# Layer norm, causal attention and sine-modulated feed-forward with residual sum

A Trainium2 kernel in raw Bass for eight cores, and a series of changes to it. Each change is traced through the code, then its result is given.

Each of eight cores handles two sequences of 2048 tokens in sixteen groups of 256, and a Python loop over slots appends instructions to one queue per engine. In each of the first 512 slots `f1` issues one 128-feature block of the first feed-forward matmul with its sine, a Relu follows one slot later into one of twelve `rb` buffers, and `f2` accumulates the second matmul into the four `psO` banks several slots behind. Layer norm, the Q/K/V projections, and the logits, exponential and weighted sum of each 128-query tile are placed ahead of the loop or at fixed slots, mostly by `plan_ln`, `plan_tile` and `plan_att`, and those whose output is in PSUM take the two `psA` banks in turn. Order across engines comes only from semaphore tokens: `mark` increments an engine's semaphore, `Landing` counts a DMA's 16, and `after` adds a wait unless an equal or larger value was already passed.

## The reference

~~~python
import numpy as np
import jax
import jax.numpy as jnp
def _softmax(x, axis=-1):
    return jax.nn.softmax(x, axis=axis)
def _gelu(x):
    return jax.nn.gelu(x, approximate=True)
def _silu(x):
    return jax.nn.silu(x)
def _sigmoid(x):
    return jax.nn.sigmoid(x)
def _layernorm(x, axis=-1, eps=1e-5):
    m = jnp.mean(x, axis=axis, keepdims=True)
    v = jnp.var(x, axis=axis, keepdims=True)
    return (x - m) / jnp.sqrt(v + eps)
def _scatter_add(tgt, idx, src, axis=0):
    return tgt.at[idx].add(src)
def _segment_sum(src, seg, n):
    return jax.ops.segment_sum(src, seg, n)
kernel_name = 'mk_prb_d1_jaxref_1024_3d6b6d'
def setup_inputs(seed: int = 0):
    np.random.seed(seed)
    _w = jnp.asarray
    def _L0_attn_setup():
        import jax, jax.numpy as jnp
        import numpy as np
        D_K = 128
        key = jax.random.key(seed)
        ks = jax.random.split(key, 5)
        B, T, D = (4, 2048, 1024)
        scale = 0.02
        return {'x': jax.random.normal(ks[0], (B, T, D), dtype=jnp.float32), 'Wq': jax.random.normal(ks[1], (D, D_K), dtype=jnp.float32) * scale, 'Wk': jax.random.normal(ks[2], (D, D_K), dtype=jnp.float32) * scale, 'Wv': jax.random.normal(ks[3], (D, D_K), dtype=jnp.float32) * scale, 'Wo': jax.random.normal(ks[4], (D_K, D), dtype=jnp.float32) * scale}
    _L0_attn_in = _L0_attn_setup()
    def _L0_ffn_setup():
        import jax, jax.numpy as jnp
        import numpy as np
        B, S, D_MODEL, D_FF = (4, 2048, 1024, 4096)
        def _quantum_transform(hidden, theta, w_real, w_imag):
            imag = w_imag * jnp.sin(theta + hidden * 0.1)
            quantum_phase = jnp.cos(theta) * w_real + jnp.sin(theta) * w_imag
            return hidden + quantum_phase * imag * 0.1
        key = jax.random.key(seed)
        ks = jax.random.split(key, 8)
        return {'x': jax.random.normal(ks[0], (B, S, D_MODEL), dtype=jnp.float32), 'W1': jax.random.normal(ks[1], (D_MODEL, D_FF), dtype=jnp.float32) * (1.0 / np.sqrt(D_MODEL)), 'b1': jnp.zeros((D_FF,), dtype=jnp.float32), 'quantum_phases': jax.random.normal(ks[2], (D_FF,), dtype=jnp.float32) * (2.0 * np.pi), 'quantum_weights_real': jax.random.normal(ks[3], (D_FF,), dtype=jnp.float32) * 0.1, 'quantum_weights_imag': jax.random.normal(ks[4], (D_FF,), dtype=jnp.float32) * 0.1, 'W2': jax.random.normal(ks[5], (D_FF, D_MODEL), dtype=jnp.float32) * (1.0 / np.sqrt(D_FF)), 'b2': jnp.zeros((D_MODEL,), dtype=jnp.float32)}
    _L0_ffn_in = _L0_ffn_setup()
    _d = {
        "L0_attn_x": _L0_attn_in["x"],
        "L0_attn_Wq": _L0_attn_in["Wq"],
        "L0_attn_Wk": _L0_attn_in["Wk"],
        "L0_attn_Wv": _L0_attn_in["Wv"],
        "L0_attn_Wo": _L0_attn_in["Wo"],
        "L0_ffn_W1": _L0_ffn_in["W1"],
        "L0_ffn_b1": _L0_ffn_in["b1"],
        "L0_ffn_quantum_phases": _L0_ffn_in["quantum_phases"],
        "L0_ffn_quantum_weights_real": _L0_ffn_in["quantum_weights_real"],
        "L0_ffn_quantum_weights_imag": _L0_ffn_in["quantum_weights_imag"],
        "L0_ffn_W2": _L0_ffn_in["W2"],
        "L0_ffn_b2": _L0_ffn_in["b2"],
    }
    _x0 = _d["L0_attn_x"]
    _d["L0_attn_x"] = jax.random.normal(jax.random.fold_in(jax.random.key(seed), 1), (16, 2048, 1024), dtype=_x0.dtype)
    del _x0
    return _d
def reference(L0_attn_x, L0_attn_Wq, L0_attn_Wk, L0_attn_Wv, L0_attn_Wo, L0_ffn_W1, L0_ffn_b1, L0_ffn_quantum_phases, L0_ffn_quantum_weights_real, L0_ffn_quantum_weights_imag, L0_ffn_W2, L0_ffn_b2):
    def _L0_attn_ref(x, Wq, Wk, Wv, Wo):
        import jax, jax.numpy as jnp
        import numpy as np
        D_K = 128
        Q = x @ Wq
        K = x @ Wk
        V = x @ Wv
        d_k = Q.shape[-1]
        logits = jnp.einsum('bqd,bkd->bqk', Q, K) * d_k ** (-0.5)
        T = logits.shape[-1]
        causal = jnp.triu(jnp.ones((T, T), dtype=bool), k=1)
        logits = jnp.where(causal, -jnp.inf, logits)
        attn = jax.nn.softmax(logits, axis=-1)
        out = jnp.einsum('bqk,bkd->bqd', attn, V)
        return out @ Wo
    def _L0_ffn_ref(x, W1, b1, quantum_phases, quantum_weights_real, quantum_weights_imag, W2, b2):
        import jax, jax.numpy as jnp
        import numpy as np
        B, S, D_MODEL, D_FF = (4, 2048, 1024, 4096)
        def _quantum_transform(hidden, theta, w_real, w_imag):
            imag = w_imag * jnp.sin(theta + hidden * 0.1)
            quantum_phase = jnp.cos(theta) * w_real + jnp.sin(theta) * w_imag
            return hidden + quantum_phase * imag * 0.1
        hidden = jnp.einsum('bsd,df->bsf', x, W1) + b1
        q = _quantum_transform(hidden, quantum_phases, quantum_weights_real, quantum_weights_imag)
        act = jax.nn.relu(q)
        return jnp.einsum('bsf,fd->bsd', act, W2) + b2
    x = L0_attn_x
    xn = _layernorm(x, axis=-1)
    x = x + _L0_attn_ref(xn, L0_attn_Wq, L0_attn_Wk, L0_attn_Wv, L0_attn_Wo) + _L0_ffn_ref(xn, L0_ffn_W1, L0_ffn_b1, L0_ffn_quantum_phases, L0_ffn_quantum_weights_real, L0_ffn_quantum_weights_imag, L0_ffn_W2, L0_ffn_b2)
    return x
~~~

## The kernel

This version passes the check below.

~~~python
import math
import numpy as np
import ml_dtypes
from contextlib import ExitStack
import concourse.bass as bass
import concourse.mybir as mybir
from concourse.bass_utils import run_bass_kernel_spmd
F32 = mybir.dt.float32
BF16 = mybir.dt.bfloat16
AF = mybir.ActivationFunctionType
ALU = mybir.AluOpType
AX = mybir.AxisListType
NCORE = 8
T = 2048
D = 1024
DK = 128
DFF = 4096
NSEQ = 2
NTOK = NSEQ * T
NCD = D // 128
NCF = DFF // 128
GT = 256
NG = NTOK // GT
GPS = T // GT
QSCALE = float(DK) ** -0.5
LNEPS = 1e-5
LAG = 5
NRB = 12
XBAR = 4
WARM = 140
RELU_ACT = 16
HEAD = 2
NWIDE = 6
PIECES = (1,) * 20 + (2,) * 6
NPIECE = len(PIECES)
FIRST = [sum(PIECES[:p]) for p in range(NPIECE)]
PIECE_OF = [p for p in range(NPIECE) for _ in range(PIECES[p])]
MAGIC = 1.5 * 2.0 ** 23
PI_HI = 3.140625
PI_LO = math.pi - PI_HI
class Queue:
    def __init__(self, sem):
        self.sem = sem
        self.count = 0
        self.items = []
        self.passed = {}
    def after(self, *tokens):
        for tok in tokens:
            if tok is None:
                continue
            sem, value = tok
            if self.passed.get(sem.name, 0) >= value:
                continue
            self.passed[sem.name] = value
            self.items.append(lambda e, sem=sem, value=value: e.wait_ge(sem, value))
    def do(self, fn):
        self.items.append(fn)
    def mark(self, fn):
        self.count += 1
        self.items.append(lambda e: fn(e).then_inc(self.sem, 1))
        return (self.sem, self.count)
    def run(self, engine):
        for fn in self.items:
            fn(engine)
class Landing:
    def __init__(self, sem):
        self.sem = sem
        self.n = 0
    def start(self, queue, fn):
        self.n += 16
        queue.do(lambda e: fn(e).then_inc(self.sem, 16))
        return (self.sem, self.n)
def build_nc():
    nc = bass.Bass("TRN2", target_bir_lowering=False)
    def dram(name, shape, dt=F32, kind="ExternalInput"):
        return nc.dram_tensor(name, shape, dt, kind=kind).ap()
    x_in = dram("x", [NTOK, D])
    w1 = dram("w1", [D * DFF])
    w2 = dram("w2", [DFF * D])
    wqkv = dram("wqkv", [128, 3 * NCD * DK])
    wo = dram("wo", [DK, D])
    fpar = dram("fpar", [128, 4 * NCF + 8])
    b2rep = dram("b2rep", [128, D])
    maskd = dram("maskd", [128, 128], BF16)
    idn = dram("idn", [128, 128], BF16)
    out = dram("out", [NTOK, D], kind="ExternalOutput")
    with ExitStack() as ctx:
        def sbuf(name, shape, dt=F32):
            return ctx.enter_context(nc.sbuf_tensor(name, shape, dt))
        def psum(name, shape, dt=F32):
            return ctx.enter_context(nc.psum_tensor(name, shape, dt))
        def sem(name):
            return ctx.enter_context(nc.semaphore(name))
        W1_sb = sbuf("W1_sb", [128, NCD * DFF], BF16)
        W2_sb = sbuf("W2_sb", [128, NCF * D], BF16)
        Wqkv_sb = sbuf("Wqkv_sb", [128, 3 * NCD * DK], BF16)
        Wq_sb, Wk_sb, Wv_sb = (Wqkv_sb[:, i * NCD * DK:(i + 1) * NCD * DK]
                               for i in range(3))
        Wo_sb = sbuf("Wo_sb", [128, D], BF16)
        fp_sb = sbuf("fp_sb", [128, 4 * NCF + 8])
        fc_sb = fp_sb[:, 4 * NCF:4 * NCF + 8]
        Rp_sb = sbuf("Rp_sb", [128, NCF])
        ph_sb = sbuf("ph_sb", [128, NCF])
        idn_sb = sbuf("idn_sb", [128, 128], BF16)
        mask_sb = sbuf("mask_sb", [128, 128], BF16)
        X = [sbuf(f"X{i}", [128, D]) for i in range(5)]
        xn_tm = sbuf("xn_tm", [128, D], BF16)
        xn = [sbuf(f"xn{i}", [128, NCD * GT], BF16) for i in range(3)]
        Q_fm = sbuf("Q_fm", [128, GT], BF16)
        K_fm = sbuf("K_fm", [128, T], BF16)
        V_tm = sbuf("V_tm", [128, T], BF16)
        lg = sbuf("lg", [128, T])
        pr = sbuf("pr", [128, T], BF16)
        pT = sbuf("pT", [128, T], BF16)
        diag = sbuf("diag", [128, 128], BF16)
        o_fm = [sbuf(f"o_fm{i}", [128, GT], BF16) for i in range(2)]
        rb = [sbuf(f"rb{i}", [128, GT], BF16) for i in range(NRB)]
        ss = [sbuf(f"ss{i}", [128, GT], BF16) for i in range(2)]
        u2 = [sbuf(f"u2{i}", [128, GT]) for i in range(2)]
        bn = [sbuf(f"bn{i}", [128, 12]) for i in range(2)]
        mv = [sbuf(f"mv{i}", [128, 2]) for i in range(2)]
        rs = [sbuf(f"rs{i}", [128, 2]) for i in range(2)]
        mx = sbuf("mx", [128, 8])
        sm = [sbuf(f"sm{i}", [128, 2]) for i in range(2)]
        psO = [psum(f"psO{i}", [128, 512]) for i in range(4)]
        psW = [psum(f"psW{i}", [128, 512]) for i in range(2)]
        psA = [psum(f"psA{i}", [128, 512]) for i in range(2)]
        pe = Queue(sem("s_pe"))
        dve = Queue(sem("s_dve"))
        act = Queue(sem("s_act"))
        pool = Queue(sem("s_pool"))
        sp = Queue(sem("s_sp"))
        land = lambda name: Landing(sem(name))
        l_const = land("l_const")
        l_idn = land("l_idn")
        l_mask = land("l_mask")
        l_b2 = [land(f"l_b2_{i}") for i in range(5)]
        l_w1 = [land(f"l_w1_{i}") for i in range(NPIECE)]
        l_w2 = [land(f"l_w2_{i}") for i in range(NPIECE)]
        l_wqkv = land("l_wqkv")
        l_xt = land("l_xt")
        l_pt = land("l_pt")
        l_wo = land("l_wo")
        l_x = [land(f"l_x{i}") for i in range(5)]
        l_h = [land(f"l_h{i}") for i in range(4)]
        l_o = [[land(f"l_o{i}{h}") for h in range(2)] for i in range(5)]
        t_x = {}
        def load_x(tile, buf, *free):
            sp.after(*free)
            t_x[tile] = l_x[buf].start(sp, lambda e: e.dma_start(
                X[buf][:], x_in[tile * 128:(tile + 1) * 128, :]))
        t_const = l_const.start(sp, lambda e: e.dma_start(fp_sb[:], fpar))
        t_idn = l_idn.start(act, lambda e: e.dma_start(idn_sb[:], idn))
        t_half = {}
        for tile in range(4):
            t_half[tile] = l_h[tile].start(sp, lambda e, tile=tile: e.dma_start(
                X[tile][:, 0:512], x_in[tile * 128:(tile + 1) * 128, 0:512]))
            t_x[tile] = l_x[tile].start(act, lambda e, tile=tile: e.dma_start(
                X[tile][:, 512:D], x_in[tile * 128:(tile + 1) * 128, 512:D]))
        t_mask = l_mask.start(sp, lambda e: e.dma_start(mask_sb[:], maskd))
        t_w1, t_w2 = {}, {}
        def load_w1(p):
            cols = NCD * PIECES[p] * 128
            src = w1[FIRST[p] * 128 * D:FIRST[p] * 128 * D + 128 * cols].rearrange(
                "(p c) -> p c", p=128)
            dst = W1_sb[:, FIRST[p] * D:FIRST[p] * D + cols]
            t_w1[p] = l_w1[p].start(pool, lambda e: e.dma_start(dst, src))
        def load_w2(p):
            cols = PIECES[p] * D
            src = w2[FIRST[p] * 128 * D:FIRST[p] * 128 * D + 128 * cols].rearrange(
                "(p c) -> p c", p=128)
            dst = W2_sb[:, FIRST[p] * D:FIRST[p] * D + cols]
            t_w2[p] = l_w2[p].start(pool, lambda e: e.dma_start(dst, src))
        def w1_block(c, k):
            p = PIECE_OF[c]
            at = FIRST[p] * D + (k * PIECES[p] + c - FIRST[p]) * 128
            return W1_sb[:, at:at + 128]
        t_ones = dve.mark(lambda e: e.memset(diag[:], 1.0))
        pe.after(t_ones)
        def idle_work(n):
            for _ in range(n):
                pe.do(lambda e: e.matmul(psO[3][:, 0:128], diag[:], diag[:], start=True,
                                         stop=True, skip_group_check=True))
        idle_work(WARM)
        b1c = fp_sb[:, 0:NCF]
        thc = fp_sb[:, NCF:2 * NCF]
        wrc = fp_sb[:, 2 * NCF:3 * NCF]
        wic = fp_sb[:, 3 * NCF:4 * NCF]
        tmp = [lg[:, i * NCF:(i + 1) * NCF] for i in range(6)]
        act.do(lambda e: e.preload_act_table_set("trig_and_small"))
        def angles():
            dve.after(t_const)
            k0 = dve.mark(lambda e: e.tensor_scalar(
                tmp[0], thc, 1.0 / math.pi, MAGIC, ALU.mult, ALU.add))
            dve.after(k0)
            k1 = dve.mark(lambda e: e.tensor_scalar(
                tmp[0], tmp[0], MAGIC, None, ALU.subtract))
            dve.after(k1)
            k2 = dve.mark(lambda e: e.scalar_tensor_tensor(
                tmp[1], tmp[0], -PI_HI, thc, ALU.mult, ALU.add))
            dve.after(k2)
            k3 = dve.mark(lambda e: e.scalar_tensor_tensor(
                tmp[1], tmp[0], -PI_LO, tmp[1], ALU.mult, ALU.add))
            act.after(k3)
            act.do(lambda e: e.activation(tmp[2], tmp[1], AF.Sin))
            t_sc = act.mark(lambda e: e.activation(
                tmp[3], tmp[1], AF.Sin, bias=fc_sb[:, 0:1]))
            return t_sc
        def phases(t_sc):
            dve.after(t_sc)
            k4 = dve.mark(lambda e: e.tensor_tensor(tmp[4], tmp[3], wrc, ALU.mult))
            k5 = dve.mark(lambda e: e.tensor_tensor(tmp[5], tmp[2], wic, ALU.mult))
            dve.after(k5)
            k6 = dve.mark(lambda e: e.tensor_tensor(tmp[4], tmp[4], tmp[5], ALU.add))
            dve.after(k6)
            t_rp = dve.mark(lambda e: e.scalar_tensor_tensor(
                Rp_sb[:], tmp[4], 0.1, wic, ALU.mult, ALU.mult))
            t_ph = dve.mark(lambda e: e.scalar_tensor_tensor(
                ph_sb[:], b1c, 0.1, tmp[1], ALU.mult, ALU.add))
            return t_rp, t_ph
        bank_no = [0]
        bank_free = [None, None]
        def take_bank():
            b = bank_no[0] % 2
            bank_no[0] += 1
            return b, bank_free[b]
        t_xn = {}
        xn_buf = [g % 3 for g in range(NG)]
        t_tm_free = {}
        f1_done = {}
        ln_ix = [0]
        def ln_stats(tile, buf):
            i = ln_ix[0] % 2
            ln_ix[0] += 1
            dve.after(t_half.get(tile, t_x[tile]))
            dve.do(lambda e: e.bn_stats(bn[i][:, 0:6], X[buf][:, 0:512]))
            dve.after(t_x[tile])
            t = dve.mark(lambda e: e.bn_stats(bn[i][:, 6:12], X[buf][:, 512:1024]))
            dve.after(t)
            t = dve.mark(lambda e: e.bn_aggr(mv[i][:], bn[i][:]))
            pool.after(t)
            t = pool.mark(lambda e: e.tensor_scalar(
                rs[i][:, 0:1], mv[i][:, 1:2], LNEPS, None, ALU.add))
            pool.after(t, t_const)
            t = pool.mark(lambda e: e.tensor_tensor(
                rs[i][:, 1:2], rs[i][:, 0:1], fc_sb[:, 1:2], ALU.pow))
            return i, t
        def ln_norm(buf, st, tm, tm_key):
            i, t = st
            dve.after(t, t_tm_free.get(tm_key))
            return dve.mark(lambda e: e.tensor_scalar(
                tm, X[buf][:], mv[i][:, 0:1], rs[i][:, 1:2],
                ALU.subtract, ALU.mult))
        def ln_transpose(tile, tm, tm_key, t_norm, copier):
            g, tt = divmod(tile, 2)
            b, free = take_bank()
            ps = psA[b][:].bitcast(BF16)
            pe.after(t_norm, t_idn, free)
            for k in range(NCD):
                fn = lambda e, k=k: e.transpose(
                    ps[:, k * 128:(k + 1) * 128], tm[:, k * 128:(k + 1) * 128],
                    idn_sb[:])
                if k < NCD - 1:
                    pe.do(fn)
            t = pe.mark(fn)
            t_tm_free[tm_key] = t
            copier.after(t, f1_done[g - 3] if g >= 3 else None)
            dst = xn[xn_buf[g]][:].rearrange("p (k n) -> p k n", k=NCD)[
                :, :, tt * 128:(tt + 1) * 128]
            src = ps.rearrange("p (k n) -> p k n", k=NCD)
            t_xn[g, tt] = bank_free[b] = copier.mark(
                (lambda e: e.copy(dst, src)) if copier is act else
                (lambda e: e.tensor_copy(dst, src)))
        def ln_move(tile, t_norm):
            g, tt = divmod(tile, 2)
            dst = xn[xn_buf[g]][:].rearrange("p (k n) -> p k n", k=NCD)[
                :, :, tt * 128:(tt + 1) * 128]
            sp.after(t_norm, f1_done[g - 3] if g >= 3 else None)
            t_xn[g, tt] = t_tm_free["tm"] = l_xt.start(
                sp, lambda e: e.dma_start_transpose(dst, xn_tm[:]))
        t_q, t_k, t_v = {}, {}, {}
        def qk(g):
            b, free = take_bank()
            xg = xn[xn_buf[g]]
            pe.after(t_xn[g, 0], t_xn[g, 1], t_wqkv, free)
            for col, w in ((0, Wq_sb), (GT, Wk_sb)):
                for k in range(NCD):
                    fn = lambda e, k=k, col=col, w=w: e.matmul(
                        psA[b][:, col:col + GT], w[:, k * DK:(k + 1) * DK],
                        xg[:, k * GT:(k + 1) * GT], start=(k == 0),
                        stop=(k == NCD - 1), skip_group_check=True)
                    if col == 0 or k < NCD - 1:
                        pe.do(fn)
            t = pe.mark(fn)
            pos = (g % GPS) * GT
            act.after(t)
            t_q[g] = act.mark(lambda e: e.activation(
                Q_fm[:], psA[b][:, 0:GT], AF.Copy, scale=QSCALE))
            t_k[g] = bank_free[b] = act.mark(lambda e: e.copy(
                K_fm[:, pos:pos + GT], psA[b][:, GT:2 * GT]))
        def vv(g):
            b, free = take_bank()
            xg = xn[xn_buf[g]]
            pe.after(t_wqkv, free)
            for tt in range(2):
                for k in range(NCD):
                    fn = lambda e, k=k, tt=tt: e.matmul(
                        psA[b][:, tt * 128:(tt + 1) * 128],
                        xg[:, k * GT + tt * 128:k * GT + (tt + 1) * 128],
                        Wv_sb[:, k * DK:(k + 1) * DK], start=(k == 0),
                        stop=(k == NCD - 1), skip_group_check=True)
                    if tt == 0 or k < NCD - 1:
                        pe.do(fn)
            t = pe.mark(fn)
            pos = (g % GPS) * GT
            act.after(t)
            t_v[g] = bank_free[b] = act.mark(lambda e: e.copy(
                V_tm[:, pos:pos + GT], psA[b][:, 0:GT]))
        state = {"exp": None, "pt": None, "pv": None}
        t_max, t_exp, t_diag, t_pt, t_o = {}, {}, {}, {}, {}
        wo_done = {}
        seg_w = lambda J, si: min((J % 16 + 1) * 128 - si * 512, 512)
        n_seg = lambda J: (J % 16) // 4 + 1
        def logits(J, si):
            g, half = divmod(J, 2)
            w = seg_w(J, si)
            last = si == n_seg(J) - 1
            b, free = take_bank()
            pe.after(t_q[g], t_k[g], t_mask, t_idn, free)
            fn = lambda e: e.matmul(
                psA[b][:, 0:w], Q_fm[:, half * 128:(half + 1) * 128],
                K_fm[:, si * 512:si * 512 + w], start=True, stop=not last,
                skip_group_check=True)
            if last:
                pe.do(fn)
                fn = lambda e: e.matmul(
                    psA[b][:, w - 128:w], idn_sb[:], mask_sb[:], start=False,
                    stop=True, skip_group_check=True)
            t = pe.mark(fn)
            dve.after(t, state["exp"])
            t = dve.mark(lambda e: e.tensor_scalar(
                lg[:, si * 512:si * 512 + w], psA[b][:, 0:w], 1.0, None,
                ALU.mult, ALU.max, accum_out=mx[:, si:si + 1]))
            bank_free[b] = t
            if last:
                dve.after(t)
                t_max[J] = dve.mark(lambda e: e.tensor_reduce(
                    mx[:, 4:5], mx[:, 0:si + 1], AX.X, ALU.max, negate=True))
        def expo(J):
            n = (J % 16 + 1) * 128
            act.do(lambda e: e.preload_act_table_set("exp_and_others"))
            act.after(t_max[J], state["pt"])
            state["exp"] = t_exp[J] = act.mark(lambda e: e.activation(
                pr[:, 0:n], lg[:, 0:n], AF.Exp, bias=mx[:, 4:5],
                accum_out=sm[J % 2][:, 0:1]))
            act.do(lambda e: e.preload_act_table_set("trig_and_small"))
            dve.after(t_exp[J])
            t = dve.mark(lambda e: e.reciprocal(sm[J % 2][:, 1:2], sm[J % 2][:, 0:1]))
            if J >= 2 * (XBAR - 1):
                dve.after(t)
                state["exp"] = t_diag[J] = dve.mark(lambda e: e.tensor_scalar(
                    pr[:, 0:n], pr[:, 0:n], sm[J % 2][:, 1:2], None, ALU.mult))
                return
            dve.after(t, state["pt"])
            t_diag[J] = dve.mark(lambda e: e.tensor_scalar(
                diag[:], idn_sb[:], sm[J % 2][:, 1:2], None, ALU.mult))
        def probs_move(J):
            n = (J % 16 + 1) * 128
            dst = pT[:, 0:n].rearrange("p (c q) -> p c q", q=128)
            sp.after(t_diag[J], state["pv"])
            state["pt"] = t_pt[J, n_seg(J) - 1] = l_pt.start(
                sp, lambda e: e.dma_start_transpose(dst, pr[:, 0:n]))
        def probs_t(J, si):
            w = seg_w(J, si)
            b, free = take_bank()
            pe.after(t_diag[J], free)
            for c in range(w // 128):
                fn = lambda e, c=c: e.matmul(
                    psA[b][:, c * 128:(c + 1) * 128],
                    pr[:, si * 512 + c * 128:si * 512 + (c + 1) * 128],
                    diag[:], start=True, stop=True, skip_group_check=True)
                if c < w // 128 - 1:
                    pe.do(fn)
            state["pt"] = t = pe.mark(fn)
            act.after(t)
            t_pt[J, si] = bank_free[b] = act.mark(lambda e: e.copy(
                pT[:, si * 512:si * 512 + w], psA[b][:, 0:w]))
        def weighted(J):
            g, half = divmod(J, 2)
            qi = J % 16
            b, free = take_bank()
            pe.after(t_pt[J, n_seg(J) - 1], t_v[g], free)
            for c in range(qi + 1):
                fn = lambda e, c=c: e.matmul(
                    psA[b][:, 0:128], V_tm[:, c * 128:(c + 1) * 128],
                    pT[:, c * 128:(c + 1) * 128], start=(c == 0),
                    stop=(c == qi), skip_group_check=True)
                if c < qi:
                    pe.do(fn)
            state["pv"] = t = pe.mark(fn)
            act.after(t, wo_done[g - 2] if g >= 2 else None)
            t_o[J] = bank_free[b] = act.mark(lambda e: e.copy(
                o_fm[g % 2][:, half * 128:(half + 1) * 128], psA[b][:, 0:128]))
        passes = [(g, a, b) for a, b in ((0, 6), (6, 12), (12, 18), (18, 25), (25, 32))
                  for g in range(2)]
        passes += [(g, 0, NCF) for g in range(2, NG)]
        units = [(0, c) for c in range(HEAD)]
        for c in range(NCF):
            units.append((1, c))
            if c + HEAD < NCF:
                units.append((0, c + HEAD))
        units += [(g, c) for g in range(2, NG) for c in range(NCF)]
        NU = len(units)
        unit_of = {units[u]: u for u in range(NU)}
        turns = [(unit_of[g, c], c == a, c == b - 1, b == NCF)
                 for g, a, b in passes for c in range(a, b)]
        wide = psW + psO
        wide_ss = [ss[0][:], ss[1][:]] + [
            lg[:, 1536 + 128 * i:1664 + 128 * i].bitcast(BF16) for i in range(NWIDE - 2)]
        rb_free = [(i, None) for i in range(NRB)]
        rb_of, rb_ix = {}, {}
        t_sin, t_stt, t_relu = {}, {}, {}
        bank_out = [None] * 4
        res = {}
        t_res = {}
        def f1(u):
            g, c = units[u]
            xg = xn[xn_buf[g]]
            bank = wide[u] if u < NWIDE else psW[u % 2]
            sines = wide_ss[u] if u < NWIDE else ss[u % 2][:]
            old = u - NWIDE if u < NWIDE + 2 else u - 2
            pe.after(t_w1[PIECE_OF[c]], t_xn[g, 0], t_xn[g, 1], t_stt.get(old))
            for k in range(NCD):
                fn = lambda e, k=k: e.matmul(
                    bank[:, 0:GT], w1_block(c, k), xg[:, k * GT:(k + 1) * GT],
                    start=(k == 0), stop=(k == NCD - 1), skip_group_check=True)
                if k < NCD - 1:
                    pe.do(fn)
            t = pe.mark(fn)
            f1_done[g] = t
            act.after(t, t_ph, t_stt.get(old))
            t_sin[u] = act.mark(lambda e: e.activation(
                sines, bank[:, 0:GT], AF.Sin, scale=0.1, bias=ph_sb[:, c:c + 1]))
            if u >= 1:
                relu(u - 1)
            dve.after(t_sin[u], t_rp, t_relu[u - 2] if 2 <= u < RELU_ACT + 2 else None)
            t_stt[u] = dve.mark(lambda e: e.scalar_tensor_tensor(
                u2[u % 2][:], sines, Rp_sb[:, c:c + 1],
                bank[:, 0:GT], ALU.mult, ALU.add))
        def on_act(u):
            return 4 <= u < RELU_ACT and u % 2 == 0
        def relu(u):
            c = units[u][1]
            i, free = rb_free.pop(0)
            rb_of[u] = rb[i]
            if on_act(u):
                act.after(t_stt[u], free)
                t_relu[u] = act.mark(lambda e: e.activation(
                    rb_of[u][:], u2[u % 2][:], AF.Relu, bias=b1c[:, c:c + 1]))
            else:
                dve.after(t_stt[u], free)
                t_relu[u] = dve.mark(lambda e: e.tensor_scalar(
                    rb_of[u][:], u2[u % 2][:], b1c[:, c:c + 1], 0.0,
                    ALU.add, ALU.max))
            rb_ix[u] = i
        def evict(g, i, done, final):
            tt, h = divmod(i, 2)
            xt = X[res[g][tt]]
            dve.after(done, t_res[g][tt] if final else None)
            partial[g, i] = bank_out[i] = dve.mark(lambda e: e.tensor_tensor(
                xt[:, h * 512:(h + 1) * 512], psO[i][:],
                xt[:, h * 512:(h + 1) * 512], ALU.add))
            return bank_out[i]
        def store(g, i, t):
            tt, h = divmod(i, 2)
            buf = res[g][tt]
            tile = 2 * g + tt
            sp.after(t)
            return l_o[buf][h].start(sp, lambda e: e.dma_start(
                out[tile * 128:(tile + 1) * 128, h * 512:(h + 1) * 512],
                X[buf][:, h * 512:(h + 1) * 512]))
        x_free = []
        partial = {}
        def wo_share(g):
            pe.after(t_wo, t_o[2 * g], t_o[2 * g + 1])
            for i in range(4):
                tt, h = divmod(i, 2)
                fn = lambda e, i=i, tt=tt, h=h: e.matmul(
                    psO[i][:], o_fm[g % 2][:, tt * 128:(tt + 1) * 128],
                    Wo_sb[:, h * 512:(h + 1) * 512], start=False,
                    stop=False, skip_group_check=True)
                if i < 3:
                    pe.do(fn)
            wo_done[g] = pe.mark(fn)
        def f2(ns):
            us = [turns[n][0] for n in ns]
            g = units[us[0]][0]
            first, last, final = turns[ns[0]][1], turns[ns[-1]][2], turns[ns[-1]][3]
            for u in us:
                pe.after(t_relu[u], t_w2[PIECE_OF[units[u][1]]])
            for i in range(4):
                tt, h = divmod(i, 2)
                if first:
                    pe.after(bank_out[i] if ns[0] else t_stt.get(2 + i))
                for u in us:
                    c = units[u][1]
                    fn = lambda e, i=i, tt=tt, h=h, u=u, c=c: e.matmul(
                        psO[i][:], rb_of[u][:, tt * 128:(tt + 1) * 128],
                        W2_sb[:, c * D + h * 512:c * D + (h + 1) * 512],
                        start=first and u == us[0], stop=last and u == us[-1],
                        skip_group_check=True)
                    if u == us[-1] and (last or i == 3):
                        done = pe.mark(fn)
                    else:
                        pe.do(fn)
                if last:
                    t = evict(g, i, done, final)
                    if final:
                        t = store(g, i, t)
                        if h == 1:
                            buf = res[g][tt]
                            x_free.append((buf, (
                                (l_o[buf][0].sem, l_o[buf][0].n), t)))
            for u in us:
                rb_free.append((rb_ix[u], done))
            for fn in after_turn.pop(ns[-1], []):
                fn()
        plan = {}
        after_turn = {}
        def at(slot, fn):
            plan.setdefault(slot, []).append(fn)
        ln_state = {}
        def take_x(tile):
            buf, free = x_free.pop(0)
            load_x(tile, buf, *free)
            return buf
        def plan_ln(g):
            base = 32 * (g - 2)
            a, b = 2 * g, 2 * g + 1
            def load(tile):
                ln_state[tile] = 4 if tile == 4 else take_x(tile)
            def stats(tile):
                ln_state[tile] = (ln_state[tile], ln_stats(tile, ln_state[tile]))
            def norm(tile):
                buf, st = ln_state[tile]
                t = ln_norm(buf, st, xn_tm[:], "tm")
                ln_state[tile] = t
                x_free.append((buf, (t,)))
            def trans(tile):
                if tile >= 2 * XBAR:
                    ln_move(tile, ln_state[tile])
                else:
                    ln_transpose(tile, xn_tm[:], "tm", ln_state[tile], dve)
            if a == 4:
                ln_state[a] = 4
            else:
                at(base + 6, lambda: load(a))
            sa, na, lb, ta, sb, nb, tb = {
                2: (21, 22, 23, 25, 30, 31, 33), 3: (12, 13, 15, 30, 20, 31, 33),
            }.get(g, (10, 15, 15, 18, 22, 26, 27))
            at(base + sa, lambda: stats(a))
            at(base + na, lambda: norm(a))
            at(base + lb, lambda: load(b))
            at(base + ta, lambda: trans(a))
            at(base + sb, lambda: stats(b))
            at(base + nb, lambda: norm(b))
            at(base + tb, lambda: trans(b))
        def usual_lag(slot):
            return 9 if slot < 62 else LAG
        lag = {}
        def plan_tile(J, l0, e0, t0, p0):
            for si in range(n_seg(J)):
                at(l0 + si, lambda si=si: logits(J, si))
                at(t0 + 2 * (si // 2), lambda si=si: probs_t(J, si))
            at(e0, lambda: expo(J))
            at(p0, lambda: weighted(J))
            for slot, less in ((2, 2), (3, 2), (4, 1), (5, 1)):
                lag[e0 + slot] = usual_lag(e0 + slot) - less
        def plan_att(g):
            base = 32 * (g - 1)
            a, b = 2 * g, 2 * g + 1
            at(base + 3, lambda: qk(g))
            at(base + 4, lambda: vv(g))
            for si in range(n_seg(a)):
                at(base + 5 + si, lambda si=si: logits(a, si))
                at(base + (16, 18, 20, 21)[si], lambda si=si: logits(b, si))
            at(base + 10, lambda: expo(a))
            at(base + 22, lambda: expo(b))
            at(base + 11, lambda: probs_move(a))
            at(base + 26, lambda: weighted(a))
            at(base + 28, lambda: probs_move(b))
            at(base + 33, lambda: weighted(b))
            few = 2 if a % 16 >= 4 else 3
            for s, e, left in ((12, 14, few), (14, 17, 3), (17, 19, 4),
                               (24, 26, few), (26, 29, 3), (29, 33, 4)):
                for slot in range(base + s, base + e):
                    lag[slot] = left
        def plan_res(g):
            base = 32 * g
            def load(tt):
                res.setdefault(g, []).append(take_x(2 * g + tt))
            for tt in range(2):
                at(base + 16 + 2 * tt, lambda tt=tt: load(tt))
                at(base + 19 + 2 * tt, lambda tt=tt: add_b2(g, tt, t_x[2 * g + tt]))
            at(base + 14, lambda: wo_share(g))
        def add_b2(g, tt, *ready):
            buf = res[g][tt]
            pool.after(*ready)
            t = l_b2[buf].start(pool, lambda e: e.dma_start(
                X[buf][:], b2rep, accum_op=ALU.add))
            t_res.setdefault(g, []).append(t)
        tms = [(xn_tm[:], "tm"), (pr[:, 0:D], "p0"), (pr[:, D:2 * D], "p1"),
               (lg[:, 1024:1536].bitcast(BF16), "lg")]
        sts, norms = {}, {}
        def norm(tile):
            norms[tile] = ln_norm(tile, sts[tile], *tms[tile])
        def stats(tile):
            sts[tile] = ln_stats(tile, tile)
        t_sc = angles()
        pool.after(t_sc)
        for p in range(4):
            load_w1(p)
        stats(0)
        load_w1(4)
        t_rp, t_ph = phases(t_sc)
        stats(1)
        load_w1(5)
        load_w1(6)
        norm(0)
        norm(1)
        ln_transpose(0, *tms[0], norms[0], act)
        idle_work(8)
        ln_transpose(1, *tms[1], norms[1], act)
        idle_work(10)
        stats(2)
        stats(3)
        norm(2)
        norm(3)
        def load_all(*pieces):
            for which, p in pieces:
                (load_w1 if which == 1 else load_w2)(p)
        load_all((2, 0), (2, 1), (2, 2), (2, 3), (2, 4), (2, 5), (1, 7), (1, 8), (1, 9),
                 (1, 10))
        t_wqkv = l_wqkv.start(pool, lambda e: e.dma_start(Wqkv_sb[:], wqkv))
        load_all((1, 11), (2, 6), (2, 7), (1, 12), (2, 8), (2, 9), (2, 10), (2, 11),
                 (1, 13), (1, 14))
        t_wo = l_wo.start(pool, lambda e: e.dma_start(Wo_sb[:], wo))
        load_all((1, 15), (1, 16), (1, 17), (2, 12), (2, 13), (1, 18), (2, 14), (2, 15),
                 (2, 16), (2, 17), (1, 19), (1, 20), (1, 21), (2, 18), (2, 19), (1, 22),
                 (2, 20), (2, 21), (2, 22), (1, 23), (1, 24), (1, 25), (2, 23), (2, 24),
                 (2, 25))
        at(0, lambda: idle_work(8))
        for tile in (2, 3):
            at(1, lambda tile=tile: ln_transpose(tile, *tms[tile], norms[tile], act))
            at(1, lambda: idle_work(16))
        at(16, lambda: load_x(4, 4, t_stt[14]))
        def first_attention():
            state["exp"] = t_rp
            dve.after(t_tm_free["lg"], t_ph)
            state["pt"] = t_tm_free["p1"]
            act.after(t_tm_free["p0"])
        res[0], res[1] = [0, 1], [2, 3]
        turn_of = {p: sum(b - a for _, a, b in passes[:p]) for p in range(11)}
        for g, p in ((0, 6), (1, 7)):
            after_turn[turn_of[p] + 2] = [lambda g=g: wo_share(g)]
            after_turn[turn_of[p + 1] - 1] = [lambda g=g: [
                add_b2(g, tt, partial[g, 2 * tt], partial[g, 2 * tt + 1])
                for tt in range(2)]]
        for g, slot in ((0, 20), (1, 28), (2, 37)):
            at(slot, lambda g=g: qk(g))
            at(slot + 1, lambda g=g: vv(g))
        at(22, first_attention)
        plan_tile(0, 22, 23, 27, 29)
        plan_tile(1, 24, 27, 31, 32)
        plan_tile(2, 33, 34, 38, 39)
        plan_tile(3, 35, 38, 42, 43)
        plan_tile(4, 40, 43, 47, 50)
        plan_tile(5, 48, 54, 58, 62)
        for slot in range(64):
            lag.setdefault(slot, usual_lag(slot))
        for g in range(2, NG):
            plan_ln(g)
        for g in range(2, NG):
            if g >= XBAR - 1:
                plan_att(g)
            plan_res(g)
        pass_end = [n for n in range(NU) if turns[n][2]]
        end_of = [min(e for e in pass_end if e >= n) for n in range(NU)]
        nxt = 0
        for slot in range(NU + 4):
            if slot < NU:
                f1(slot)
            elif slot == NU:
                relu(NU - 1)
            for fn in plan.pop(slot, []):
                fn()
            while nxt < NU and slot - nxt >= lag.get(slot, LAG):
                end = end_of[nxt]
                ns = [nxt] if nxt < end - 2 else list(range(nxt, end + 1))
                if len(ns) > 1 and slot < end + min(3, lag.get(slot, LAG)):
                    break
                assert all(turns[n][0] < slot for n in ns)
                f2(ns)
                nxt = ns[-1] + 1
        assert nxt == NU and not plan and not after_turn
        for buf in range(5):
            for h in range(2):
                if l_o[buf][h].n:
                    sp.after((l_o[buf][h].sem, l_o[buf][h].n))
        with nc.Block() as block:
            @block.sync
            def _(e):
                sp.run(e)
            @block.gpsimd
            def _(e):
                pool.run(e)
            @block.vector
            def _(e):
                dve.run(e)
            @block.scalar
            def _(e):
                act.run(e)
            @block.tensor
            def _(e):
                pe.run(e)
    return nc
def kernel(L0_attn_x, L0_attn_Wq, L0_attn_Wk, L0_attn_Wv, L0_attn_Wo,
           L0_ffn_W1, L0_ffn_b1, L0_ffn_quantum_phases,
           L0_ffn_quantum_weights_real, L0_ffn_quantum_weights_imag,
           L0_ffn_W2, L0_ffn_b2):
    f32 = lambda a: np.ascontiguousarray(np.asarray(a, dtype=np.float32))
    x = f32(L0_attn_x)
    wq, wk, wv, wo = f32(L0_attn_Wq), f32(L0_attn_Wk), f32(L0_attn_Wv), f32(L0_attn_Wo)
    w1, w2 = f32(L0_ffn_W1), f32(L0_ffn_W2)
    b2 = f32(L0_ffn_b2)
    def by_piece(w, axes):
        return np.concatenate([np.ascontiguousarray(
            w(slice(128 * FIRST[p], 128 * (FIRST[p] + PIECES[p]))).transpose(axes)
        ).reshape(-1) for p in range(NPIECE)])
    w1r = by_piece(lambda f: w1[:, f].reshape(NCD, 128, -1), (1, 0, 2))
    w2r = by_piece(lambda f: w2[f].reshape(-1, 128, D), (1, 0, 2))
    rows = lambda w: w.reshape(NCD, 128, DK).transpose(1, 0, 2).reshape(128, NCD * DK)
    wqkv = np.ascontiguousarray(np.concatenate([rows(wq), rows(wk), rows(wv)], axis=1))
    per_feat = lambda a: f32(a).reshape(NCF, 128).T
    fpar = np.ascontiguousarray(np.concatenate(
        [per_feat(L0_ffn_b1), per_feat(L0_ffn_quantum_phases),
         per_feat(L0_ffn_quantum_weights_real),
         per_feat(L0_ffn_quantum_weights_imag)], axis=1))
    b2rep = np.ascontiguousarray(np.broadcast_to(b2.reshape(1, D), (128, D)))
    maskd = np.where(np.triu(np.ones((128, 128), dtype=bool), k=1),
                     np.float32(-1e9), np.float32(0.0)).astype(ml_dtypes.bfloat16)
    idn = np.eye(128, dtype=ml_dtypes.bfloat16)
    fcst = np.zeros((128, 8), dtype=np.float32)
    fcst[:, 0] = math.pi / 2
    fcst[:, 1] = -0.5
    fpar = np.ascontiguousarray(np.concatenate([fpar, fcst], axis=1))
    nc = build_nc()
    in_maps = []
    for i in range(NCORE):
        xc = np.ascontiguousarray(x[NSEQ * i:NSEQ * (i + 1)].reshape(NTOK, D))
        in_maps.append({
            "x": xc, "w1": w1r, "w2": w2r, "wqkv": wqkv, "wo": wo,
            "fpar": fpar, "b2rep": b2rep, "maskd": maskd, "idn": idn,
        })
    res = run_bass_kernel_spmd(nc, in_maps, core_ids=list(range(NCORE)))
    outs = [r["out"].reshape(NSEQ, T, D) for r in res.results]
    return np.ascontiguousarray(np.concatenate(outs, axis=0))
~~~

## The check

Each version is built for the chip and then run in the instruction-level simulator with its race detector on. The run must end, and the outputs must be finite and agree with the reference within bounds. A version can fail by a data race (a PSUM bank conflict among them), a semaphore race, a deadlock, NaN or inf, wrong values, a read of memory that it has not written, or a refusal by the build. The simulator fills memory that was never written with NaN and refuses most reads of bytes that still belong to an earlier tile.

## Change 1, to the kernel above

~~~diff
--- before.py
+++ after.py
@@ -28,6 +28,7 @@
 NRB = 12
 XBAR = 4
 WARM = 140
+VMASK = 6
 RELU_ACT = 16
 HEAD = 2
 NWIDE = 6
@@ -326,34 +327,51 @@
             w = seg_w(J, si)
             last = si == n_seg(J) - 1
             b, free = take_bank()
+            on_pe = last and J < VMASK
             pe.after(t_q[g], t_k[g], t_mask, t_idn, free)
             fn = lambda e: e.matmul(
                 psA[b][:, 0:w], Q_fm[:, half * 128:(half + 1) * 128],
-                K_fm[:, si * 512:si * 512 + w], start=True, stop=not last,
+                K_fm[:, si * 512:si * 512 + w], start=True, stop=not on_pe,
                 skip_group_check=True)
-            if last:
+            if on_pe:
                 pe.do(fn)
                 fn = lambda e: e.matmul(
                     psA[b][:, w - 128:w], idn_sb[:], mask_sb[:], start=False,
                     stop=True, skip_group_check=True)
             t = pe.mark(fn)
             dve.after(t, state["exp"])
-            t = dve.mark(lambda e: e.tensor_scalar(
-                lg[:, si * 512:si * 512 + w], psA[b][:, 0:w], 1.0, None,
-                ALU.mult, ALU.max, accum_out=mx[:, si:si + 1]))
+            seen = w - 128 if last and not on_pe else w
+            if seen:
+                t = dve.mark(lambda e: e.tensor_scalar(
+                    lg[:, si * 512:si * 512 + seen], psA[b][:, 0:seen], 1.0, None,
+                    ALU.mult, ALU.max, accum_out=mx[:, si:si + 1]))
+            top = si if seen else si - 1
+            if last and not on_pe:
+                top += 1
+                own = lg[:, si * 512 + seen:si * 512 + w]
+                dve.after(t_mask)
+                t = dve.mark(lambda e: e.tensor_tensor(
+                    own, psA[b][:, seen:w], mask_sb[:], ALU.add))
+                dve.after(t)
+                t = dve.mark(lambda e: e.tensor_reduce(
+                    mx[:, top:top + 1], own, AX.X, ALU.max))
             bank_free[b] = t
             if last:
                 dve.after(t)
                 t_max[J] = dve.mark(lambda e: e.tensor_reduce(
-                    mx[:, 4:5], mx[:, 0:si + 1], AX.X, ALU.max, negate=True))
+                    mx[:, 5:6], mx[:, 0:top + 1], AX.X, ALU.max, negate=True))
         def expo(J):
             n = (J % 16 + 1) * 128
             act.do(lambda e: e.preload_act_table_set("exp_and_others"))
             act.after(t_max[J], state["pt"])
             state["exp"] = t_exp[J] = act.mark(lambda e: e.activation(
-                pr[:, 0:n], lg[:, 0:n], AF.Exp, bias=mx[:, 4:5],
+                pr[:, 0:n], lg[:, 0:n], AF.Exp, bias=mx[:, 5:6],
                 accum_out=sm[J % 2][:, 0:1]))
             act.do(lambda e: e.preload_act_table_set("trig_and_small"))
+            if J >= 2 * XBAR - 2:
+                scale(J)
+        def scale(J):
+            n = (J % 16 + 1) * 128
             dve.after(t_exp[J])
             t = dve.mark(lambda e: e.reciprocal(sm[J % 2][:, 1:2], sm[J % 2][:, 0:1]))
             if J >= 2 * (XBAR - 1):
@@ -556,7 +574,7 @@
             else:
                 at(base + 6, lambda: load(a))
             sa, na, lb, ta, sb, nb, tb = {
-                2: (21, 22, 23, 25, 30, 31, 33), 3: (12, 13, 15, 30, 20, 31, 33),
+                2: (21, 22, 23, 27, 29, 33, 34), 3: (12, 13, 15, 30, 20, 31, 33),
             }.get(g, (10, 15, 15, 18, 22, 26, 27))
             at(base + sa, lambda: stats(a))
             at(base + na, lambda: norm(a))
@@ -573,9 +591,8 @@
                 at(l0 + si, lambda si=si: logits(J, si))
                 at(t0 + 2 * (si // 2), lambda si=si: probs_t(J, si))
             at(e0, lambda: expo(J))
+            at(e0 + 1, lambda: scale(J))
             at(p0, lambda: weighted(J))
-            for slot, less in ((2, 2), (3, 2), (4, 1), (5, 1)):
-                lag[e0 + slot] = usual_lag(e0 + slot) - less
         def plan_att(g):
             base = 32 * (g - 1)
             a, b = 2 * g, 2 * g + 1
@@ -670,12 +687,12 @@
             at(slot, lambda g=g: qk(g))
             at(slot + 1, lambda g=g: vv(g))
         at(22, first_attention)
-        plan_tile(0, 22, 23, 27, 29)
-        plan_tile(1, 24, 27, 31, 32)
-        plan_tile(2, 33, 34, 38, 39)
-        plan_tile(3, 35, 38, 42, 43)
-        plan_tile(4, 40, 43, 47, 50)
-        plan_tile(5, 48, 54, 58, 62)
+        plan_tile(0, 22, 25, 29, 31)
+        plan_tile(1, 28, 31, 35, 37)
+        plan_tile(2, 34, 37, 41, 42)
+        plan_tile(3, 40, 43, 47, 49)
+        plan_tile(4, 46, 50, 54, 56)
+        plan_tile(5, 53, 57, 61, 63)
         for slot in range(64):
             lag.setdefault(slot, usual_lag(slot))
         for g in range(2, NG):
@@ -697,7 +714,8 @@
             while nxt < NU and slot - nxt >= lag.get(slot, LAG):
                 end = end_of[nxt]
                 ns = [nxt] if nxt < end - 2 else list(range(nxt, end + 1))
-                if len(ns) > 1 and slot < end + min(3, lag.get(slot, LAG)):
+                if len(ns) > 1 and slot < end + (8 if slot < 62 else
+                                                 min(3, lag.get(slot, LAG))):
                     break
                 assert all(turns[n][0] < slot for n in ns)
                 f2(ns)
~~~

The change masks tiles from `VMASK` on with the Vector engine, moves the reciprocal into `scale`, holds pass ends longer, and reschedules the first six attention tiles. Two things are to be checked: whether every `logits` call reads `Q_fm` before the next group's `qk` overwrites it, and whether every column of `mx[:, 0:top + 1]` belongs to the current tile when the final maximum is taken.

`Q_fm` is a single buffer, and `qk(g)` rewrites all 256 columns on ACT after `act.after(t)`, where `t` marks the last K matmul. The calls for groups 0 to 2 sit at slots 20, 28 and 37. `plan_tile(1, 28, 31, 35, 37)` also puts `logits(1, 0)` at slot 28, and `qk(1)` was registered first, so PE receives its matmuls and directly after them the one that reads `Q_fm[:, 128:256]` for group 0.

That read waits for `t_q[0]`, `t_k[0]`, `t_mask`, `t_idn` and `free`, and `free` is the bank's copy from the transpose at slot 27. None of these is `t_q[1]`, and ACT's write waits only for the matmul before the read. Nothing orders the two accesses. Tile 3 at slot 40, behind `qk(2)` at 37, is a second fault, but slot 28 comes earlier in every queue.

In `mx`, tiles below `VMASK` fill columns 0 to `si`. Later tiles end at `si + 1`, or at `si` when `seen` is 0, so `top` is at most 4 and column 5 stays apart. That place holds; the unordered write of `Q_fm` is a data race.

Verdict: it fails with a data race.

Result: the version failed with a data race.

~~~text
RaceCondition: Single-core race (core 0)
WRITE(Q_fm) without proper synchronization with prior op READ(Q_fm) which is PE instruction #597, but this WRITE is only synchronized with PE instructions through #596.
Prior Instruction I-6237 :  PE Matmult out=[dt.float32@psA1_set:[[512, 128], [1, 256]]] in=[dt.bfloat16@K_fm_set:[[2048, 128], [1, 256]], dt.bfloat16@Q_fm_set+128:[[256, 128], [1, 128]]] start_tensor_calc=True stop_tensor_calc=False tile_size=(128, 128) tile_position=(0, 0) 
Current Instruction I-3827 : ACT Activation out=[dt.bfloat16@Q_fm_set:[[256, 128], [1, 256]]] in=[dt.float32@psA0_set:[[512, 128], [1, 256]], 0, 0.08838834764831845, 0] func=ActivationFunctionType.Copy  update:S[s_act]++1
~~~

## Change 2, to the kernel above

~~~diff
--- before.py
+++ after.py
@@ -29,9 +29,9 @@
 XBAR = 4
 WARM = 140
 RELU_ACT = 16
-HEAD = 2
+HEAD = 5
 NWIDE = 6
-PIECES = (1,) * 20 + (2,) * 6
+PIECES = (1, 1, 1, 1, 1, 1, 2, 2, 2, 2, 2, 4, 4, 4, 4)
 NPIECE = len(PIECES)
 FIRST = [sum(PIECES[:p]) for p in range(NPIECE)]
 PIECE_OF = [p for p in range(NPIECE) for _ in range(PIECES[p])]
@@ -142,7 +142,6 @@
         l_pt = land("l_pt")
         l_wo = land("l_wo")
         l_x = [land(f"l_x{i}") for i in range(5)]
-        l_h = [land(f"l_h{i}") for i in range(4)]
         l_o = [[land(f"l_o{i}{h}") for h in range(2)] for i in range(5)]
         t_x = {}
         def load_x(tile, buf, *free):
@@ -151,12 +150,8 @@
                 X[buf][:], x_in[tile * 128:(tile + 1) * 128, :]))
         t_const = l_const.start(sp, lambda e: e.dma_start(fp_sb[:], fpar))
         t_idn = l_idn.start(act, lambda e: e.dma_start(idn_sb[:], idn))
-        t_half = {}
         for tile in range(4):
-            t_half[tile] = l_h[tile].start(sp, lambda e, tile=tile: e.dma_start(
-                X[tile][:, 0:512], x_in[tile * 128:(tile + 1) * 128, 0:512]))
-            t_x[tile] = l_x[tile].start(act, lambda e, tile=tile: e.dma_start(
-                X[tile][:, 512:D], x_in[tile * 128:(tile + 1) * 128, 512:D]))
+            load_x(tile, tile)
         t_mask = l_mask.start(sp, lambda e: e.dma_start(mask_sb[:], maskd))
         t_w1, t_w2 = {}, {}
         def load_w1(p):
@@ -232,9 +227,8 @@
         def ln_stats(tile, buf):
             i = ln_ix[0] % 2
             ln_ix[0] += 1
-            dve.after(t_half.get(tile, t_x[tile]))
+            dve.after(t_x[tile])
             dve.do(lambda e: e.bn_stats(bn[i][:, 0:6], X[buf][:, 0:512]))
-            dve.after(t_x[tile])
             t = dve.mark(lambda e: e.bn_stats(bn[i][:, 6:12], X[buf][:, 512:1024]))
             dve.after(t)
             t = dve.mark(lambda e: e.bn_aggr(mv[i][:], bn[i][:]))
@@ -401,8 +395,8 @@
             act.after(t, wo_done[g - 2] if g >= 2 else None)
             t_o[J] = bank_free[b] = act.mark(lambda e: e.copy(
                 o_fm[g % 2][:, half * 128:(half + 1) * 128], psA[b][:, 0:128]))
-        passes = [(g, a, b) for a, b in ((0, 6), (6, 12), (12, 18), (18, 25), (25, 32))
-                  for g in range(2)]
+        passes = [(0, 0, 5), (1, 0, 5), (0, 5, 10), (1, 5, 10), (0, 10, 17),
+                  (1, 10, 17), (0, 17, 25), (1, 17, 25), (0, 25, 32), (1, 25, 32)]
         passes += [(g, 0, NCF) for g in range(2, NG)]
         units = [(0, c) for c in range(HEAD)]
         for c in range(NCF):
@@ -448,7 +442,7 @@
                 u2[u % 2][:], sines, Rp_sb[:, c:c + 1],
                 bank[:, 0:GT], ALU.mult, ALU.add))
         def on_act(u):
-            return 4 <= u < RELU_ACT and u % 2 == 0
+            return 0 <= u < RELU_ACT and u % 2 == 0
         def relu(u):
             c = units[u][1]
             i, free = rb_free.pop(0)
@@ -630,30 +624,26 @@
         norm(1)
         ln_transpose(0, *tms[0], norms[0], act)
         idle_work(8)
-        ln_transpose(1, *tms[1], norms[1], act)
+        ln_transpose(1, *tms[1], norms[1], dve)
         idle_work(10)
         stats(2)
+        load_w2(0)
         stats(3)
         norm(2)
         norm(3)
-        def load_all(*pieces):
-            for which, p in pieces:
-                (load_w1 if which == 1 else load_w2)(p)
-        load_all((2, 0), (2, 1), (2, 2), (2, 3), (2, 4), (2, 5), (1, 7), (1, 8), (1, 9),
-                 (1, 10))
+        for p in (7, -1, -2, -3, -4, 8, 9):
+            load_w1(p) if p > 0 else load_w2(-p)
         t_wqkv = l_wqkv.start(pool, lambda e: e.dma_start(Wqkv_sb[:], wqkv))
-        load_all((1, 11), (2, 6), (2, 7), (1, 12), (2, 8), (2, 9), (2, 10), (2, 11),
-                 (1, 13), (1, 14))
+        for p in (-5, -6, 10, -7, 11):
+            load_w1(p) if p > 0 else load_w2(-p)
         t_wo = l_wo.start(pool, lambda e: e.dma_start(Wo_sb[:], wo))
-        load_all((1, 15), (1, 16), (1, 17), (2, 12), (2, 13), (1, 18), (2, 14), (2, 15),
-                 (2, 16), (2, 17), (1, 19), (1, 20), (1, 21), (2, 18), (2, 19), (1, 22),
-                 (2, 20), (2, 21), (2, 22), (1, 23), (1, 24), (1, 25), (2, 23), (2, 24),
-                 (2, 25))
-        at(0, lambda: idle_work(8))
-        for tile in (2, 3):
-            at(1, lambda tile=tile: ln_transpose(tile, *tms[tile], norms[tile], act))
-            at(1, lambda: idle_work(16))
-        at(16, lambda: load_x(4, 4, t_stt[14]))
+        for p in (-8, -9, -10, 12, -11, 13, -12, 14, -13, -14):
+            load_w1(p) if p > 0 else load_w2(-p)
+        for slot in range(1, HEAD):
+            at(slot, lambda: idle_work(8))
+        at(2, lambda: ln_transpose(2, *tms[2], norms[2], act))
+        at(3, lambda: ln_transpose(3, *tms[3], norms[3], act))
+        at(13, lambda: load_x(4, 4, t_stt[10]))
         def first_attention():
             state["exp"] = t_rp
             dve.after(t_tm_free["lg"], t_ph)
~~~

The change lengthens the unit head, regroups weight pieces and passes, loads early `x` tiles whole, and moves early relus, transposes and idle matmuls. Two things are to be checked: whether each turn's `f2` follows its unit's relu with an `rb` buffer always available under the new `units` and `passes`, and whether `idle_work` writes `psO[3]` only before `f1` fills that bank.

`units` starts with five blocks of group 0; then `(1, c)` is unit 5+2c up to c = 27, and `(0, c)` is 2c−4 from c = 5. Against the new `passes` a unit leads its turn by at most 4: `(1, 4)` is unit 13 and turn 9. Below slot 62 the smallest lag is 7, so three closing turns go no earlier than slot `end`+5, where `f1` has already issued the Relu of unit `end`+4. At slot 62 turns 53 to 57 use units up to 58, and turns 61 to 63 go at slot 66. From turn 64 on a turn is its own unit and is held at least 2 slots. With lag at most 9, slot s has s pops against at least s−9 returns: nine of twelve `rb` buffers.

`idle_work` writes `psO[3]` before slot 0 and in slots 1 to 4. `wide` is `psW + psO`, so `f1(5)` fills that bank in slot 5, behind them on PE. The Trainium skill's page "TensorE: Matmul & The Clock Gate" states that matmuls complete in program order, and `f1(5)` opens with `start=True`. The first `f2` waits for `t_stt[5]` before reusing the bank. Both places hold.

Verdict: it passes the check.

Result: the version passed the check.

## Change 3, to the kernel above

~~~diff
--- before.py
+++ after.py
@@ -28,6 +28,7 @@
 NRB = 12
 XBAR = 4
 WARM = 140
+VMASK = 6
 RELU_ACT = 16
 HEAD = 2
 NWIDE = 6
@@ -326,34 +327,51 @@
             w = seg_w(J, si)
             last = si == n_seg(J) - 1
             b, free = take_bank()
+            on_pe = last and J < VMASK
             pe.after(t_q[g], t_k[g], t_mask, t_idn, free)
             fn = lambda e: e.matmul(
                 psA[b][:, 0:w], Q_fm[:, half * 128:(half + 1) * 128],
-                K_fm[:, si * 512:si * 512 + w], start=True, stop=not last,
+                K_fm[:, si * 512:si * 512 + w], start=True, stop=not on_pe,
                 skip_group_check=True)
-            if last:
+            if on_pe:
                 pe.do(fn)
                 fn = lambda e: e.matmul(
                     psA[b][:, w - 128:w], idn_sb[:], mask_sb[:], start=False,
                     stop=True, skip_group_check=True)
             t = pe.mark(fn)
             dve.after(t, state["exp"])
-            t = dve.mark(lambda e: e.tensor_scalar(
-                lg[:, si * 512:si * 512 + w], psA[b][:, 0:w], 1.0, None,
-                ALU.mult, ALU.max, accum_out=mx[:, si:si + 1]))
+            seen = w - 128 if last and not on_pe else w
+            if seen:
+                t = dve.mark(lambda e: e.tensor_scalar(
+                    lg[:, si * 512:si * 512 + seen], psA[b][:, 0:seen], 1.0, None,
+                    ALU.mult, ALU.max, accum_out=mx[:, si:si + 1]))
+            top = si if seen else si - 1
+            if last and not on_pe:
+                top += 1
+                own = lg[:, si * 512 + seen:si * 512 + w]
+                dve.after(t_mask)
+                t = dve.mark(lambda e: e.tensor_tensor(
+                    own, psA[b][:, seen:w], mask_sb[:], ALU.add))
+                dve.after(t)
+                t = dve.mark(lambda e: e.tensor_reduce(
+                    mx[:, top:top + 1], own, AX.X, ALU.max))
             bank_free[b] = t
             if last:
                 dve.after(t)
                 t_max[J] = dve.mark(lambda e: e.tensor_reduce(
-                    mx[:, 4:5], mx[:, 0:si + 1], AX.X, ALU.max, negate=True))
+                    mx[:, 5:6], mx[:, 0:top + 1], AX.X, ALU.max, negate=True))
         def expo(J):
             n = (J % 16 + 1) * 128
             act.do(lambda e: e.preload_act_table_set("exp_and_others"))
             act.after(t_max[J], state["pt"])
             state["exp"] = t_exp[J] = act.mark(lambda e: e.activation(
-                pr[:, 0:n], lg[:, 0:n], AF.Exp, bias=mx[:, 4:5],
+                pr[:, 0:n], lg[:, 0:n], AF.Exp, bias=mx[:, 5:6],
                 accum_out=sm[J % 2][:, 0:1]))
             act.do(lambda e: e.preload_act_table_set("trig_and_small"))
+            if J >= 2 * XBAR - 2:
+                scale(J)
+        def scale(J):
+            n = (J % 16 + 1) * 128
             dve.after(t_exp[J])
             t = dve.mark(lambda e: e.reciprocal(sm[J % 2][:, 1:2], sm[J % 2][:, 0:1]))
             if J >= 2 * (XBAR - 1):
@@ -556,7 +574,7 @@
             else:
                 at(base + 6, lambda: load(a))
             sa, na, lb, ta, sb, nb, tb = {
-                2: (21, 22, 23, 25, 30, 31, 33), 3: (12, 13, 15, 30, 20, 31, 33),
+                2: (21, 22, 23, 27, 29, 33, 34), 3: (12, 13, 15, 30, 20, 31, 33),
             }.get(g, (10, 15, 15, 18, 22, 26, 27))
             at(base + sa, lambda: stats(a))
             at(base + na, lambda: norm(a))
@@ -573,9 +591,8 @@
                 at(l0 + si, lambda si=si: logits(J, si))
                 at(t0 + 2 * (si // 2), lambda si=si: probs_t(J, si))
             at(e0, lambda: expo(J))
+            at(e0 + 1, lambda: scale(J))
             at(p0, lambda: weighted(J))
-            for slot, less in ((2, 2), (3, 2), (4, 1), (5, 1)):
-                lag[e0 + slot] = usual_lag(e0 + slot) - less
         def plan_att(g):
             base = 32 * (g - 1)
             a, b = 2 * g, 2 * g + 1
@@ -697,7 +714,8 @@
             while nxt < NU and slot - nxt >= lag.get(slot, LAG):
                 end = end_of[nxt]
                 ns = [nxt] if nxt < end - 2 else list(range(nxt, end + 1))
-                if len(ns) > 1 and slot < end + min(3, lag.get(slot, LAG)):
+                if len(ns) > 1 and slot < end + (8 if slot < 62 else
+                                                 min(3, lag.get(slot, LAG))):
                     break
                 assert all(turns[n][0] < slot for n in ns)
                 f2(ns)
~~~

The change masks tiles from `VMASK` on with the Vector engine, issues `scale` one slot after `expo` for early tiles, and holds pass ends longer in place of the reduced lags. Two things are to be checked: whether `diag` is rewritten only after the previous tile's `probs_t` and before its own, and whether the longer hold never needs more than `NRB` `rb` buffers.

`scale(J)` writes `diag` at slots 24, 28, 35, 39, 44 and 55 for tiles 0 to 5, and `probs_t` reads it at 27, 31, 38, 42, 47 and 58. Each write is therefore issued after the previous tile's read and before its own. In the queues, `dve.after(t, state["pt"])` waits for the previous tile's last `probs_t` matmul, and `probs_t` waits for `t_diag[J]`. The idle matmuls that read `diag` precede `logits(0, 0)` on PE, and tile 0's write follows that call through `t_max` and `t_exp`. From tile 6 on, `scale` multiplies `pr` in place and leaves `diag` alone.

At slot s, s Relus have popped an `rb` buffer and `nxt` turns have returned one. With lag 9 a single turn n goes at slot n+9, which leaves 9 out. The three closing turns wait for slot `end`+8, where `nxt` is still `end`−2: 10 out, and 8 in the next slot.

At slot 62 the count is 62−53 = 9; from there the lag is at most 5 and the hold at most 3, so it shrinks. `NRB` is 12, so `rb_free.pop(0)` always finds a buffer.

Verdict: it passes the check.

Result: the version passed the check.
